# A change to a kernel

A Trainium2 kernel in Tile for eight cores. Each change is traced through the code before it is run; then its result is given, and at the end why.

## The inputs

From the reference program:

~~~python
kernel_name = 'mk_adj_preln_d4_adj_r2_6d8cc0'
~~~

The reference program's inputs, by name, type and shape, before any split over the cores:

~~~text
x: bfloat16 [64, 128, 64]
adj: bfloat16 [64, 128, 128]
L1_gnn_W1: bfloat16 [128, 192]
L1_gnn_b1: bfloat16 [192]
L1_gnn_W2: bfloat16 [192, 64]
L1_gnn_b2: bfloat16 [64]
L2_gnn_gamma: bfloat16 [64]
L2_gnn_beta: bfloat16 [64]
L2_gnn_W: bfloat16 [64, 64]
L2_gnn_b: bfloat16 [64]
L3_gnn_W: bfloat16 [64, 64]
L3_gnn_a: bfloat16 [128, 1]
~~~

## The kernel

This version passes the check below. Lines that stand in the diff are not repeated here, as marked.

~~~python
from concourse import mybir, bass
from concourse.kernels.custom_comms.mesh import tile_mesh_allgather_device
F32 = mybir.dt.float32
BF = mybir.dt.bfloat16
I32 = mybir.dt.int32
OP = mybir.AluOpType
AF = mybir.ActivationFunctionType
X = mybir.AxisListType.X
NG = 8
NP = 4
SHARD = ("core_a", "core_b", "hbm")
ALL = [list(range(8))]
CHUNKS = [
    [(0, 4, 128)],
    [(4, 4, 128)],
    [(8, 4, 128)],
    [(12, 4, 128)],
    [(16, 3, 92), (19, 4, 50)],
    [(23, 12, 16)],
]
def input_shard_spec():
    return {"x": (SHARD, None, None), "adj": (SHARD, None, None)}
def kernel(tc, ins, outs):
    nc = tc.nc
    V, S, G, T = nc.vector, nc.scalar, nc.gpsimd, nc.tensor
    goff = {}
    cw = []
    e = 0
    for ch in CHUNKS:
        c0 = e
        for (s0, ns, n) in ch:
            goff[s0] = e
            e += ns * n
        cw.append((c0, e - c0))
    E = e
    cnt = [sum(ns for ch in CHUNKS for (s0, ns, n) in ch if n > j) for j in range(128)]
    HS = [slice(0, 4), slice(4, 8)]
    with tc.tile_pool(name="c", bufs=1) as C, \
# ... lines 39 to 89 stand in the diff
        V.memset(c128[:], 128.0)
        inv128 = C.tile([128, 128], BF, name="inv128")
        V.memset(inv128[:], 1.0 / 128)
# ... lines 93 to 99 stand in the diff
        pidx = C.tile([128, 1], F32, name="pidx")
        G.iota(pidx[:], pattern=[[0, 1]], base=0, channel_multiplier=1, allow_small_or_imprecise_dtypes=True)
        iota = C.tile([128, 128], BF, name="iota")
        G.iota(iota[:], pattern=[[1, 128]], base=0, channel_multiplier=0, allow_small_or_imprecise_dtypes=True)
        niota = C.tile([128, 128], BF, name="niota")
        V.tensor_scalar(niota[:], iota[:], -1.0, None, OP.mult)
        tri = C.tile([128, 128], BF, name="tri")
        G.affine_select(out=tri[:], in_=ones[:], compare_op=OP.is_ge, fill=0.0, base=0,
                        pattern=[[1, 128]], channel_multiplier=-1)
        ncnt = C.tile([128, 128], BF, name="ncnt")
        j = 0
        while j < 128:
            k = j
            while k < 128 and cnt[k] == cnt[j]:
# ... lines 114 to 119 stand in the diff
            q = slice(64 * hh, 64 * hh + 64)
            G.tensor_copy(nwu[q, hh, :], wsum[q, 0:128])
            G.tensor_copy(nwu[q, 2, q], wsum[q, 128:192])
        b1f = C.tile([128, 2], F32, name="b1f")
        G.tensor_copy(b1f[:], cols[:, 0:2])
        nb1 = C.tile([128, 2], F32, name="nb1")
        G.tensor_scalar(nb1[:], cols[:, 0:2], -1.0, None, OP.mult)
        w2n = C.tile([128, 64], BF, name="w2n")
        G.tensor_scalar(w2n[:], w2s[:], -1.0, None, OP.mult)
        def big(name):
            return C.tile([128, NG, 128], BF, name=name)
        m, at, mt, ct, pt, pm, mtp, rt, mbias, ast, asc = [big(n) for n in
            ("m", "at", "mt", "ct", "pt", "pm", "mtp", "rt", "mbias", "ast", "asc")]
        nemp = C.tile([128, NP, 3, 128], BF, name="nemp")
        ohs = [C.tile([128, 4, E], BF, name="oh%d" % h) for h in range(2)]
        key = C.tile([128, NG], F32, name="key")
        d = C.tile([128, NG], F32, name="d")
        rdeg = C.tile([128, NG], F32, name="rdeg")
        lnd = C.tile([128, NG], F32, name="lnd")
        sd = C.tile([128, NG], F32, name="sd")
# ... lines 140 to 197 stand in the diff
            T.matmul(p[:], lhsT=ones[:], rhs=mtp[:, hs, :], start=True, stop=False)
            T.matmul(p[:], lhsT=inv128[:], rhs=ncnt[:].unsqueeze(1).to_broadcast([128, 4, 128]), start=False, stop=True)
            pv = p[:].rearrange("p (a t) k -> p a t k", t=2)
            S.activation(nemp[:, 2 * h:2 * h + 2, 0:2, :], pv, AF.Relu, scale=-1.0)
            for i in range(2):
                q = slice(64 * i, 64 * i + 64)
# ... lines 204 to 221 stand in the diff
                T.matmul(pc[:, i:i + 1], lhsT=at[:, 4 * h + i, :], rhs=ones[:, 0:1], start=True, stop=True)
# ... lines 223 to 240 stand in the diff
        S.copy(w1t[:], pw[:])
        pw = ps([128, 64])
        for hh in range(2):
            T.matmul(pw[64 * hh:64 * hh + 64, :], lhsT=w1t[:], rhs=w2s[:], start=True, stop=True)
# ... lines 245 to 256 stand in the diff
        resm = C.tile([128, 2, 128], BF, name="resm")
        KB = 16
        fmk = C.tile([128, KB * 256], BF, name="fmk")
        fnb = C.tile([128, 3, KB], BF, name="fnb")
        ft = C.tile([128, KB, 128], F32, name="ft")
        state = {}
        def setup(pr):
            gp = (2 * pr, 2 * pr + 1)
            hh = h1[pr // 2]
            l0 = (2 * pr) % 4
            pT = ps([128, 128], BF)
            T.transpose(pT[:], hh[:, l0:l0 + 2, :], ident[:])
            hT = W.tile([128, 128], BF, name="hT")
            S.copy(hT[:], pT[:])
            pX = ps([128, 128])
            for i in range(2):
                T.matmul(pX[64 * i:64 * i + 64, :], lhsT=hh[:, l0 + i, :], rhs=pm[:, gp[i], :], start=True, stop=True)
            xp = W.tile([128, 128], BF, name="xp")
            S.copy(xp[:], pX[:])
            pV = ps([128, 512])
            T.matmul(pV[:], lhsT=hT[:], rhs=wv[:], start=True, stop=True)
            nv = nva[:, pr]
            S.activation(nv.rearrange("p t h -> p (t h)"), pV[:, 0:384], AF.Copy, scale=-1.0)
            vw = W.tile([128, 2, 64], BF, name="vw")
            V.tensor_tensor(vw[:], bc[:, 0:1, :].to_broadcast([128, 2, 64]),
                            pV[:, 384:512].rearrange("p (g o) -> p g o", g=2), OP.subtract)
            pU = ps([128, 3, 128])
            for t in range(3):
                T.matmul(pU[:, t, :], lhsT=nwu[:, t, :], rhs=xp[:], start=True, stop=True)
# ... lines 286 to 298 stand in the diff
                G.dma_start(out=dnv[:], in_=nva[:, pr])
                G.memset(acc[:], 0.0)
                for k0 in range(0, 128, KB):
                    G.dma_start(out=fmk[:], in_=dmk[k0:k0 + KB, :, :].rearrange("k g r -> (k g r)").unsqueeze(0).to_broadcast([128, KB * 256]))
                    with nc.allow_non_contiguous_dma(reason="fallback columns"):
                        for i in range(2):
                            G.dma_start(out=fnb[:, i, :], in_=dnv[k0:k0 + KB, i, 0:128].rearrange("k h -> h k"))
                            G.dma_start(out=fnb[64 * i:64 * i + 64, 2, :], in_=dnv[k0:k0 + KB, i, 128:192].rearrange("k h -> h k"))
                    fm = fmk[:].rearrange("p (k g r) -> p k g r", g=2, r=128)
                    for t in range(3):
                        ub = nua[:, pr, t, :].unsqueeze(1).to_broadcast([128, KB, 128])
                        vb = fnb[:, t, :].unsqueeze(2).to_broadcast([128, KB, 128])
                        G.tensor_tensor(ft[:], vb, ub, OP.subtract)
                        G.tensor_scalar(ft[:], ft[:], 0.0, None, OP.max)
                        if t < 2:
                            G.tensor_tensor(ft[:], ft[:], vb, OP.subtract)
                            G.tensor_tensor(ft[:], ft[:], fm[:, :, t, :], OP.mult)
                        else:
                            for i in range(2):
                                q = slice(64 * i, 64 * i + 64)
                                G.tensor_tensor(ft[q], ft[q], fm[q, :, i, :], OP.mult)
                        w = KB
                        while w > 1:
                            w //= 2
                            G.tensor_tensor(ft[:, 0:w, :], ft[:, 0:w, :], ft[:, w:2 * w, :], OP.add)
                        G.tensor_tensor(acc[:, t, :], acc[:, t, :], ft[:, 0, :], OP.add)
                G.tensor_tensor(cr[:], cr[:], acc[:], OP.add)
        def main(pr, hooks):
            gp = (2 * pr, 2 * pr + 1)
# ... lines 328 to 334 stand in the diff
                T.matmul(R[64 * i:64 * i + 64, 0:ns, 0:n], lhsT=lhsT, rhs=rhs, start=first[i], stop=stop, skip_group_check=True)
                first[i] = False
            def blocks(ch, c0):
                for (s0, ns, n) in ch:
                    o = goff[s0] - c0
                    for b in range(0, ns, 4):
                        k = min(4, ns - b)
                        yield o + b * n, k, n
            for ci, ch in enumerate(CHUNKS):
                c0, w = cw[ci]
                pg0 = ps([128, 512])
                for i in range(2):
                    T.matmul(pg0[64 * i:64 * i + 64, 0:w], lhsT=nv[:, 0, 64 * i:64 * i + 64], rhs=oh[:, l0, c0:c0 + w], start=True, stop=True)
                pg1 = ps([128, 512])
                for i in range(2):
                    T.matmul(pg1[64 * i:64 * i + 64, 0:w], lhsT=nv[:, 1, 64 * i:64 * i + 64], rhs=oh[:, l0 + 1, c0:c0 + w], start=True, stop=True)
                pg2 = ps([128, 512])
                for i in range(2):
                    T.matmul(pg2[64 * i:64 * i + 64, 0:w], lhsT=nv[:, i, 128:192], rhs=oh[:, l0 + i, c0:c0 + w], start=True, stop=False, skip_group_check=True)
                for bi, (s0, ns, n) in enumerate(ch):
                    o = goff[s0] - c0
                    for i in range(2):
                        q = slice(64 * i, 64 * i + 64)
                        T.matmul(pg2[q, o:o + ns * n].rearrange("p (s n) -> p s n", s=ns), lhsT=nwu[:, 2, q],
                                 rhs=xp[:, 0:n].unsqueeze(1).to_broadcast([128, ns, n]), start=False, stop=True, skip_group_check=True)
                ty = TP.tile([128, 512], BF, name="ty")
                S.copy(ty[:, 0:w], pg1[:, 0:w])
                tz = TP.tile([128, 512], BF, name="tz")
                S.activation(tz[:, 0:w], pg2[:, 0:w], AF.Relu, bias=b1f[:, 1:2])
                tx = TP.tile([128, 512], BF, name="tx")
                for t, src, dst in ((0, pg0, tx), (1, ty, ty)):
                    for (s0, ns, n) in ch:
                        o = goff[s0] - c0
                        V.tensor_tensor(dst[:, o:o + ns * n].rearrange("p (s n) -> p s n", s=ns),
                                        src[:, o:o + ns * n].rearrange("p (s n) -> p s n", s=ns),
                                        nu[:, t, 0:n].unsqueeze(1).to_broadcast([128, ns, n]), OP.min)
                bl = list(blocks(ch, c0))
                v3 = lambda tl, o, k, n: tl[:, o:o + k * n].rearrange("p (s n) -> p s n", s=k)
                for (o, k, n) in bl:
                    red(0, w2n[:], v3(tx, o, k, n), k, n)
                    red(1, w2n[:], v3(ty, o, k, n), k, n)
                for (o, k, n) in bl:
                    for i in range(2):
# ... lines 378 to 389 stand in the diff
            for s in range(4):
                T.matmul(pO[:], lhsT=Rs[:, s, :], rhs=ident[:], start=(s == 0), stop=(s == 3))
            op_ = W.tile([128, 2, 64], BF, name="op")
            S.copy(op_[:], pO[:].rearrange("p (g o) -> p g o", g=2))
            pF = ps([128, 2, 64])
# ... lines 395 to 411 stand in the diff
        wl3 = C.tile([128, 2, 64], BF, name="wl3")
        s1b = C.tile([128, 2, 128], BF, name="s1b")
        s2b = C.tile([128, 2, 128], BF, name="s2b")
        wa = C.tile([128, 2], F32, name="wa")
        for t in (wl2, wl3, s1b, s2b):
            G.memset(t[:], 0.0)
        for t in range(2):
            junk = W.tile([128, 64], F32, name="junk")
            G.tensor_tensor(junk[:], wsm[:, 1, :], bc[:, 2 + t, :], OP.mult)
            V.reduce_sum(wa[:, t:t + 1], junk[:], axis=X)
        for hh in range(2):
            q = slice(64 * hh, 64 * hh + 64)
            G.tensor_copy(wl2[q, hh, :], wsm[q, 0, :])
# ... lines 425 to 456 stand in the diff
        tile_mesh_allgather_device(tc, sta[:], st[:], "R p f -> S p R f", replica_groups=ALL)
        qT = []
        for pr in range(NP):
            p = ps([128, 128])
            for i in range(2):
                q = slice(64 * i, 64 * i + 64)
                T.matmul(p[q, :], lhsT=h2[pr][:, i, :], rhs=ast[:, 2 * pr + i, :], start=True, stop=False)
                T.matmul(p[q, :], lhsT=h2[pr][:, i, :], rhs=ident[:], start=False, stop=True)
            t = W.tile([128, 128], BF, name="qT", bufs=NP)
            S.copy(t[:], p[:])
            qT.append(t)
        one1 = C.tile([1, 1], F32, name="one1")
        V.memset(one1[:], 1.0 / 8192)
        pb = ps([128, 2])
        for k in range(2):
            for r in range(8):
                for hh in range(2):
                    T.matmul(pb[64 * hh:64 * hh + 64, k:k + 1], lhsT=sta[:, r, 64 * k:64 * k + 64], rhs=one1[:],
                             start=(r == 0), stop=(r == 7), skip_group_check=True)
        bst = C.tile([128, 2], F32, name="bst")
        V.tensor_copy(bst[:], pb[:])
        msq = C.tile([128, 1], F32, name="msq")
        V.tensor_tensor(msq[:], bst[:, 0:1], bst[:, 0:1], OP.mult)
        bv = C.tile([128, 1], F32, name="bv")
        V.tensor_tensor(bv[:], bst[:, 1:2], msq[:], OP.subtract)
        br = C.tile([128, 1], F32, name="br")
        S.activation(br[:], bv[:], AF.Ln, bias=eps[:, 0:1])
        S.activation(br[:], br[:], AF.Exp, scale=-0.5)
        scl = C.tile([128, 1], F32, name="scl")
        V.tensor_tensor(scl[:], br[:], gb[:, 0:1], OP.mult)
        ms = C.tile([128, 1], F32, name="ms")
        V.tensor_tensor(ms[:], bst[:, 0:1], scl[:], OP.mult)
        sh = C.tile([128, 1], F32, name="sh")
        V.tensor_tensor(sh[:], gb[:, 1:2], ms[:], OP.subtract)
        wsc = C.tile([128, 2, 64], BF, name="wsc")
        V.tensor_scalar(wsc[:], wl2[:], scl[:, 0:1], None, OP.mult)
        shb = C.tile([128, 128], BF, name="shb")
        V.tensor_scalar(shb[0:64, :], ones[0:64, :], sh[0:64, 0:1], None, OP.mult)
        pcb = ps([128, 64])
        T.matmul(pcb[:], lhsT=shb[0:64, :], rhs=wsm[0:64, 0, :], start=True, stop=True)
        cb = C.tile([128, 64], BF, name="cb")
        V.tensor_tensor(cb[:], pcb[:], bc[:, 1, :], OP.add)
        x3 = C.tile([128, NG, 64], F32, name="x3")
        xo = C.tile([128, NG, 64], BF, name="xo")
        for pr in range(NP):
            gs = slice(2 * pr, 2 * pr + 2)
            p = ps([128, 2, 64])
            T.matmul(p[:], lhsT=qT[pr][:], rhs=wsc[:], start=True, stop=False, skip_group_check=True)
            for i in range(2):
                T.matmul(p[:, i, :], lhsT=ast[:, 2 * pr + i, :], rhs=cb[:], start=False, stop=False, skip_group_check=True)
                T.matmul(p[:, i, :], lhsT=ident[:], rhs=cb[:], start=False, stop=True, skip_group_check=True)
            lr = W.tile([128, 2, 64], F32, name="lr")
            S.activation(lr[:], p[:], AF.Relu, scale=0.99)
            V.scalar_tensor_tensor(lr[:], p[:], 0.01, lr[:], OP.mult, OP.add)
            V.tensor_tensor(x3[:, gs, :], lr[:], x2[:, gs, :], OP.add)
            h3 = ln(x3, gs, "3")
            pT = ps([128, 128], BF)
            T.transpose(pT[:], h3[:], ident[:])
            hT = W.tile([128, 128], BF, name="hT3")
            S.copy(hT[:], pT[:])
            pW = ps([128, 2, 64])
            T.matmul(pW[:], lhsT=hT[:], rhs=wl3[:], start=True, stop=True)
            wh = W.tile([128, 2, 64], BF, name="wh")
            S.copy(wh[:], pW[:])
            pZ = ps([128, 2, 128])
            T.matmul(pZ[:], lhsT=hT[:], rhs=s1b[:], start=True, stop=False, skip_group_check=True)
            for i in range(2):
                T.matmul(pZ[:, i, :], lhsT=s2b[:, i, :], rhs=hT[:], start=False, stop=False, skip_group_check=True)
            T.matmul(pZ[:], lhsT=ident[:], rhs=mbias[:, gs, :], start=False, stop=True, skip_group_check=True)
            mx = W.tile([128, 2], F32, name="mx")
            V.tensor_reduce(mx[:], pZ[:], axis=X, op=OP.max)
            nmx = W.tile([128, 2], F32, name="nmx")
            m2 = W.tile([128, 2], F32, name="m2")
            V.tensor_scalar(m2[:], mx[:], 0.2, None, OP.mult)
            V.tensor_tensor(nmx[:], m2[:], mx[:], OP.max)
            V.tensor_scalar(nmx[:], nmx[:], -1.0, None, OP.mult)
            lz = W.tile([128, 2, 128], F32, name="lz")
            S.activation(lz[:], pZ[:], AF.Relu, scale=0.8)
            V.scalar_tensor_tensor(lz[:], pZ[:], 0.2, lz[:], OP.mult, OP.add)
            pe = W.tile([128, 2, 128], BF, name="pe")
            rs = W.tile([128, 2], F32, name="rs")
            for i in range(2):
                S.activation(pe[:, i, :], lz[:, i, :], AF.Exp, bias=nmx[:, i:i + 1], accum_out=rs[:, i:i + 1])
            pP = ps([128, 2, 128], BF)
            for i in range(2):
                T.transpose(pP[:, i, :], pe[:, i, :], ident[:])
            pT_ = W.tile([128, 2, 128], BF, name="pTs")
            V.tensor_copy(pT_[:], pP[:])
            pY = ps([128, 2, 64])
            for i in range(2):
                T.matmul(pY[:, i, :], lhsT=pT_[:, i, :], rhs=wh[:, i, :], start=True, stop=True)
            ri = W.tile([128, 2], F32, name="ri")
            V.reciprocal(ri[:], rs[:])
            y = W.tile([128, 2, 64], F32, name="y")
            V.tensor_tensor(y[:], pY[:], ri[:].unsqueeze(2).to_broadcast([128, 2, 64]), OP.mult)
            ymin = W.tile([128, 2, 64], F32, name="ymin")
            V.tensor_scalar(ymin[:], y[:], 0.0, None, OP.min)
            ey = W.tile([128, 2, 64], F32, name="ey")
            S.activation(ey[:], ymin[:], AF.Exp)
            V.tensor_scalar(y[:], y[:], 0.0, -1.0, OP.max, OP.add)
            V.tensor_tensor(y[:], y[:], x3[:, gs, :], OP.add)
            V.tensor_tensor(xo[:, gs, :], y[:], ey[:], OP.add)
        every = C.tile([128, 8, NG * 64], BF, name="every")
        tile_mesh_allgather_device(tc, every[:], xo[:].rearrange("p g f -> p (g f)"), "R p f -> S p R f", replica_groups=ALL)
        out = outs[0]
        for r in range(0, 8, 4):
            eng = nc.sync if r == 0 else nc.scalar
            eng.dma_start(out=out[8 * r:8 * r + 32, :, :].rearrange("g j f -> j g f"),
                          in_=every[:, r:r + 4, :].rearrange("p r (g f) -> p (r g) f", g=NG))
~~~

## The check

Each version is built for the chip and then run in the instruction-level simulator with its race detector on. The run must end, and the outputs must be finite and agree with the reference within bounds. A version can fail by a data race, a semaphore race, a deadlock, NaN or inf, wrong values, a read of memory that it has not written, or a refusal by the build. The simulator fills memory that was never written with NaN and refuses most reads of bytes that still belong to an earlier tile. Tile gives a tile its slot at its first write; tiles of one tag take their slots in the order in which the code first writes them, while other ready work may be reordered; a deadlock over slots is found when the kernel is built. The race detector takes semaphore waits and drains, with what follows from them, as order. Queue order serves between TensorE's matmuls and transposes, except in the row-tile case below; on another engine it does not order a compute instruction's write after an earlier compute instruction's read, whatever the distance. It also counts as data races, when nothing orders them, two engines on one PSUM bank and 32-partition quadrant, reads included; two matmuls from different row tiles of one tiling mode into one bank and quadrant; and two Pool instructions in which different Q7 cores both read or both write the same 16 partitions, the cores being counted from each operand's start partition. A wait on an engine's compute instruction covers its earlier compute instructions. Most reads of SBUF or PSUM bytes last written under another tensor's name are refused, padding included.

## Change 1, to the kernel above

~~~diff
--- before.py
+++ after.py
@@ -39,51 +39,11 @@
             tc.tile_pool(name="w", bufs=2) as W, \
             tc.tile_pool(name="tp", bufs=4) as TP, \
             tc.tile_pool(name="dr", bufs=1, space=bass.MemoryType.DRAM) as DR, \
-            tc.psum_pool(name="ps", bufs=5) as PS, \
-            tc.psum_pool(name="st", bufs=1) as PST, \
+            tc.psum_pool(name="ps", bufs=6) as PS, \
             tc.psum_pool(name="pr", bufs=2) as PR:
         def ps(shape, dt=F32, tag="G"):
             return PS.tile(shape, dt, tag=tag, name="ps")
         S.preload_act_table_set("natural_log_exp_and_others")
-        wv = C.tile([128, 512], BF, name="wv")
-        V.memset(wv[:], 0.0)
-        a_sb = C.tile([128, NG, 128], BF, name="a_sb")
-        x0 = C.tile([128, NG, 64], BF, name="x0")
-        adj, xin = ins["adj"], ins["x"]
-        for h in range(2):
-            g = slice(4 * h, 4 * h + 4)
-            nc.sync.dma_start(out=a_sb[:, g, :], in_=adj[g, :, :].rearrange("g j k -> j g k"))
-        nc.scalar.dma_start(out=x0[:], in_=xin[:, :, :].rearrange("g j f -> j g f"))
-        w1d = ins["L1_gnn_W1"][:, :].rearrange("(t f) h -> f t h", t=2)
-        w1s = C.tile([128, 2, 192], BF, name="w1s")
-        nc.scalar.dma_start(out=w1s[0:64], in_=w1d)
-        nc.scalar.dma_start(out=w1s[64:128], in_=w1d)
-        for hh in range(2):
-            nc.sync.dma_start(out=wv[64 * hh:64 * hh + 64, 192 * hh:192 * hh + 192], in_=w1d[:, 1, :])
-        cols = C.tile([128, 4], BF, name="cols")
-        b1 = ins["L1_gnn_b1"]
-        col = lambda ap: ap.rearrange("(p o) -> p o", o=1)
-        w2s = C.tile([128, 64], BF, name="w2s")
-        w2c = C.tile([128, 2, 64], BF, name="w2c")
-        V.memset(w2c[:], 0.0)
-        bc = C.tile([128, 4, 64], BF, name="bc")
-        wsm = C.tile([128, 2, 64], BF, name="wsm")
-        with nc.allow_non_contiguous_dma(reason="parameter columns"):
-            nc.sync.dma_start(out=cols[:, 0:1], in_=col(b1[0:128]))
-            for hh in range(2):
-                nc.sync.dma_start(out=cols[64 * hh:64 * hh + 64, 1:2], in_=col(b1[128:192]))
-            nc.sync.dma_start(out=w2s[:], in_=ins["L1_gnn_W2"][0:128, :])
-            for hh in range(2):
-                nc.sync.dma_start(out=w2c[64 * hh:64 * hh + 64, hh, :], in_=ins["L1_gnn_W2"][128:192, :])
-            nc.sync.dma_start(out=bc[:, 0, :], in_=ins["L1_gnn_b2"][:].unsqueeze(0).to_broadcast([128, 64]))
-            nc.sync.dma_start(out=bc[:, 1, :], in_=ins["L2_gnn_b"][:].unsqueeze(0).to_broadcast([128, 64]))
-            nc.sync.dma_start(out=bc[:, 2:4, :], in_=ins["L3_gnn_a"][:, :].rearrange("(t f) o -> o t f", t=2).to_broadcast([128, 2, 64]))
-            for hh in range(2):
-                q = slice(64 * hh, 64 * hh + 64)
-                nc.sync.dma_start(out=cols[q, 2:3], in_=col(ins["L2_gnn_gamma"][:]))
-                nc.sync.dma_start(out=cols[q, 3:4], in_=col(ins["L2_gnn_beta"][:]))
-                nc.sync.dma_start(out=wsm[q, 0, :], in_=ins["L2_gnn_W"][:, :])
-                nc.sync.dma_start(out=wsm[q, 1, :], in_=ins["L3_gnn_W"][:, :])
         ones = C.tile([128, 128], BF, name="ones")
         V.memset(ones[:], 1.0)
         c128 = C.tile([128, 128], BF, name="c128")
@@ -93,7 +53,6 @@
         eps = C.tile([128, 1], F32, name="eps")
         V.memset(eps[:], 1e-5)
         nwu = C.tile([128, 3, 128], BF, name="nwu")
-        V.memset(nwu[:], 0.0)
         ident = C.tile([128, 128], BF, name="ident")
         G.affine_select(out=ident[:], in_=ones[:], compare_op=OP.is_equal, fill=0.0, base=0,
                         pattern=[[-1, 128]], channel_multiplier=1)
@@ -114,6 +73,45 @@
                 k += 1
             V.memset(ncnt[:, j:k], -float(cnt[j]))
             j = k
+        wv = C.tile([128, 512], BF, name="wv")
+        V.memset(wv[:], 0.0)
+        a_sb = C.tile([128, NG, 128], BF, name="a_sb")
+        x0 = C.tile([128, NG, 64], BF, name="x0")
+        adj, xin = ins["adj"], ins["x"]
+        nc.sync.dma_start(out=a_sb[:, 0:4, :], in_=adj[0:4, :, :].rearrange("g j k -> j g k"))
+        nc.sync.dma_start(out=x0[:], in_=xin[:, :, :].rearrange("g j f -> j g f"))
+        nc.sync.dma_start(out=a_sb[:, 4:8, :], in_=adj[4:8, :, :].rearrange("g j k -> j g k"))
+        w1d = ins["L1_gnn_W1"][:, :].rearrange("(t f) h -> f t h", t=2)
+        w1s = C.tile([128, 2, 192], BF, name="w1s")
+        nc.scalar.dma_start(out=w1s[0:64], in_=w1d)
+        nc.scalar.dma_start(out=w1s[64:128], in_=w1d)
+        for hh in range(2):
+            nc.sync.dma_start(out=wv[64 * hh:64 * hh + 64, 192 * hh:192 * hh + 192], in_=w1d[:, 1, :])
+        cols = C.tile([128, 4], BF, name="cols")
+        b1 = ins["L1_gnn_b1"]
+        col = lambda ap: ap.rearrange("(p o) -> p o", o=1)
+        w2s = C.tile([128, 64], BF, name="w2s")
+        w2c = C.tile([128, 2, 64], BF, name="w2c")
+        V.memset(w2c[:], 0.0)
+        V.memset(nwu[:], 0.0)
+        bc = C.tile([128, 4, 64], BF, name="bc")
+        wsm = C.tile([128, 2, 64], BF, name="wsm")
+        with nc.allow_non_contiguous_dma(reason="parameter columns"):
+            nc.sync.dma_start(out=cols[:, 0:1], in_=col(b1[0:128]))
+            for hh in range(2):
+                nc.sync.dma_start(out=cols[64 * hh:64 * hh + 64, 1:2], in_=col(b1[128:192]))
+            nc.sync.dma_start(out=w2s[:], in_=ins["L1_gnn_W2"][0:128, :])
+            for hh in range(2):
+                nc.sync.dma_start(out=w2c[64 * hh:64 * hh + 64, hh, :], in_=ins["L1_gnn_W2"][128:192, :])
+            nc.sync.dma_start(out=bc[:, 0, :], in_=ins["L1_gnn_b2"][:].unsqueeze(0).to_broadcast([128, 64]))
+            nc.sync.dma_start(out=bc[:, 1, :], in_=ins["L2_gnn_b"][:].unsqueeze(0).to_broadcast([128, 64]))
+            nc.sync.dma_start(out=bc[:, 2:4, :], in_=ins["L3_gnn_a"][:, :].rearrange("(t f) o -> o t f", t=2).to_broadcast([128, 2, 64]))
+            for hh in range(2):
+                q = slice(64 * hh, 64 * hh + 64)
+                nc.sync.dma_start(out=cols[q, 2:3], in_=col(ins["L2_gnn_gamma"][:]))
+                nc.sync.dma_start(out=cols[q, 3:4], in_=col(ins["L2_gnn_beta"][:]))
+                nc.sync.dma_start(out=wsm[q, 0, :], in_=ins["L2_gnn_W"][:, :])
+                nc.sync.dma_start(out=wsm[q, 1, :], in_=ins["L3_gnn_W"][:, :])
         wsum = C.tile([128, 192], BF, name="wsum")
         G.tensor_tensor(wsum[:], w1s[:, 0, :], w1s[:, 1, :], OP.add)
         for hh in range(2):
@@ -140,58 +138,70 @@
         nrd = C.tile([128, NG], F32, name="nrd")
         viol = C.tile([128, 2], F32, name="viol")
         x1 = C.tile([128, NG, 64], F32, name="x1")
-        def ln(xt, gs, name):
+        def ln_stages(xt, gs, name, res):
             n = gs.stop - gs.start
             s = W.tile([128, n], F32, tag="ln_s%d" % n, name="ln_s")
-            V.reduce_sum(s[:], xt[:, gs, :], axis=X)
             nm = W.tile([128, n], F32, tag="ln_m%d" % n, name="ln_m")
-            V.tensor_scalar(nm[:], s[:], -1.0 / 64, None, OP.mult)
             xc = W.tile([128, n, 64], F32, tag="ln_xc%d" % n, name="ln_xc")
-            V.tensor_tensor(xc[:], xt[:, gs, :], nm[:].unsqueeze(2).to_broadcast([128, n, 64]), OP.add)
             sq = W.tile([128, n, 64], F32, tag="ln_sq%d" % n, name="ln_sq")
-            S.activation(sq[:], xc[:], AF.Square, scale=0.125)
             v = W.tile([128, n], F32, tag="ln_v%d" % n, name="ln_v")
-            V.reduce_sum(v[:], sq[:], axis=X)
             r = W.tile([128, n], F32, tag="ln_r%d" % n, name="ln_r")
-            S.activation(r[:], v[:], AF.Ln, bias=eps[:, 0:1])
-            S.activation(r[:], r[:], AF.Exp, scale=-0.5)
             h = W.tile([128, n, 64], BF, tag="ln_h" + name, name="ln_h", bufs=NG // n)
-            V.scalar_tensor_tensor(h[:], xc[:], 0.0, r[:].unsqueeze(2).to_broadcast([128, n, 64]), OP.max, OP.mult)
-            return h
+            res.append(h)
+            def a():
+                V.reduce_sum(s[:], xt[:, gs, :], axis=X)
+                V.tensor_scalar(nm[:], s[:], -1.0 / 64, None, OP.mult)
+                V.tensor_tensor(xc[:], xt[:, gs, :], nm[:].unsqueeze(2).to_broadcast([128, n, 64]), OP.add)
+                S.activation(sq[:], xc[:], AF.Square, scale=0.125)
+            def b():
+                V.reduce_sum(v[:], sq[:], axis=X)
+                S.activation(r[:], v[:], AF.Ln, bias=eps[:, 0:1])
+                S.activation(r[:], r[:], AF.Exp, scale=-0.5)
+            def c():
+                V.scalar_tensor_tensor(h[:], xc[:], 0.0, r[:].unsqueeze(2).to_broadcast([128, n, 64]), OP.max, OP.mult)
+            return a, b, c
+        def ln(xt, gs, name):
+            res = []
+            for f in ln_stages(xt, gs, name, res):
+                f()
+            return res[0]
+        h0 = [None, None]
         h1 = [None, None]
-        pA = []
-        for h in range(2):
+        pk = [None, None]
+        def s_tr(h):
             p = ps([128, 4, 128], BF)
             for i in range(4):
                 T.transpose(p[:, i, :], a_sb[:, 4 * h + i, :], ident[:])
-            pA.append(p)
-        def struct_a(h):
-            hs = HS[h]
-            V.tensor_scalar(mt[:, hs, :], pA[h][:], 0.0, None, OP.is_gt)
-            S.copy(at[:, hs, :], pA[h][:])
+            V.tensor_scalar(mt[:, HS[h], :], p[:], 0.0, None, OP.is_gt)
+            S.copy(at[:, HS[h], :], p[:])
+        def s_m(h):
+            V.tensor_scalar(m[:, HS[h], :], a_sb[:, HS[h], :], 0.0, None, OP.is_gt)
+        def s_pre(h):
+            pk[h] = ps([128, 4, 128])
+            T.matmul(pk[h][:], lhsT=inv128[:], rhs=niota[:].unsqueeze(1).to_broadcast([128, 4, 128]), start=True, stop=False)
+        def s_key(h):
             pc = ps([128, 2, 4])
             for i in range(4):
                 T.matmul(pc[:, 0, i:i + 1], lhsT=mt[:, 4 * h + i, :], rhs=c128[:, 0:1], start=True, stop=True)
-            V.tensor_scalar(key[:, hs], pc[:, 0, :], pidx[:, 0:1], None, OP.subtract)
-            p = ps([128, 4, 128])
-            T.matmul(p[:], lhsT=c128[:], rhs=mt[:, hs, :], start=True, stop=False)
-            T.matmul(p[:], lhsT=inv128[:], rhs=niota[:].unsqueeze(1).to_broadcast([128, 4, 128]), start=False, stop=True)
-            V.tensor_tensor(ct[:, hs, :], p[:], key[:, hs].unsqueeze(2).to_broadcast([128, 4, 128]), OP.is_lt)
+            T.matmul(pk[h][:], lhsT=c128[:], rhs=mt[:, HS[h], :], start=False, stop=True)
+            V.tensor_scalar(key[:, HS[h]], pc[:, 0, :], pidx[:, 0:1], None, OP.subtract)
+        def s_ct(h):
+            V.tensor_tensor(ct[:, HS[h], :], pk[h][:], key[:, HS[h]].unsqueeze(2).to_broadcast([128, 4, 128]), OP.is_lt)
+        def s_pm(h):
             pc2 = ps([128, 4])
             for i in range(4):
                 T.matmul(pc2[:, i:i + 1], lhsT=ct[:, 4 * h + i, :], rhs=ones[:, 0:1], start=True, stop=True)
-            V.tensor_tensor(pm[:, hs, :], iota[:].unsqueeze(1).to_broadcast([128, 4, 128]),
+            V.tensor_tensor(pm[:, HS[h], :], iota[:].unsqueeze(1).to_broadcast([128, 4, 128]),
                             pc2[:].unsqueeze(2).to_broadcast([128, 4, 128]), OP.is_equal)
-        def struct_b(h):
-            hs = HS[h]
-            V.tensor_scalar(m[:, hs, :], a_sb[:, hs, :], 0.0, None, OP.is_gt)
+        def s_mtp(h):
             p = ps([128, 4, 128])
             for i in range(4):
                 T.matmul(p[:, i, :], lhsT=m[:, 4 * h + i, :], rhs=pm[:, 4 * h + i, :], start=True, stop=True)
-            S.copy(mtp[:, hs, :], p[:])
+            S.copy(mtp[:, HS[h], :], p[:])
+        def s_rt(h):
             p = ps([128, 4, 128])
-            T.matmul(p[:], lhsT=tri[:], rhs=mtp[:, hs, :], start=True, stop=True)
-            V.tensor_tensor(rt[:, hs, :], p[:], mtp[:, hs, :], OP.mult)
+            T.matmul(p[:], lhsT=tri[:], rhs=mtp[:, HS[h], :], start=True, stop=True)
+            V.tensor_tensor(rt[:, HS[h], :], p[:], mtp[:, HS[h], :], OP.mult)
         def struct_c(h):
             hs = HS[h]
             p = ps([128, 4, 128])
@@ -204,18 +214,19 @@
                 S.activation(nemp[q, 2 * h:2 * h + 2, 2, :], pv[q, :, i, :], AF.Relu, scale=-1.0)
             junk = W.tile([1, 512], BF, name="junkv")
             S.activation(junk[:], p[0:1].rearrange("p a k -> p (a k)"), AF.Relu, accum_out=viol[0:1, h:h + 1])
+            G.tensor_copy(rsum[0:1, h:h + 1], viol[0:1, h:h + 1])
             p = ps([128, 4, 128], BF)
             for i in range(4):
                 T.transpose(p[:, i, :], pm[:, 4 * h + i, :], ident[:])
             S.copy(pt[:, hs, :], p[:])
-        def onehot(h, lo, hi):
+        def onehot(h, lo, hi, eng=None):
             for ch in CHUNKS:
                 for (s0, ns, n) in ch:
                     for i in range(ns):
                         if lo <= s0 + i < hi:
                             o = goff[s0] + i * n
-                            V.tensor_scalar(ohs[h][:, :, o:o + n], rt[:, HS[h], 0:n], float(s0 + i + 1), None, OP.is_equal)
-        def lay0(h):
+                            (eng or V).tensor_scalar(ohs[h][:, :, o:o + n], rt[:, HS[h], 0:n], float(s0 + i + 1), None, OP.is_equal)
+        def degrees(h):
             hs = HS[h]
             pc = ps([128, 4])
             for i in range(4):
@@ -223,18 +234,38 @@
             V.tensor_copy(d[:, hs], pc[:])
             V.tensor_scalar(rdeg[:, hs], d[:, hs], 1.0, None, OP.max)
             V.reciprocal(rdeg[:, hs], rdeg[:, hs])
+        def lay0(h):
+            hs = HS[h]
             p = ps([128, 4, 64])
             for i in range(4):
                 T.matmul(p[:, i, :], lhsT=at[:, 4 * h + i, :], rhs=h0[h][:, i, :], start=True, stop=True)
             V.tensor_tensor(x1[:, hs, :], p[:], rdeg[:, hs].unsqueeze(2).to_broadcast([128, 4, 64]), OP.mult)
             V.tensor_tensor(x1[:, hs, :], x1[:, hs, :], x0[:, hs, :], OP.add)
-        h0 = [None, None]
-        struct_a(0)
-        h0[0] = ln(x0, HS[0], "0")
-        struct_b(0)
-        lay0(0)
-        h1[0] = ln(x1, HS[0], "1")
-        onehot(0, 0, 8)
+        EN = mybir.EngineType
+        with tc.manual_schedule(engines={EN.DVE, EN.Activation, EN.PE}):
+            s_pre(0)
+            s_tr(0)
+            r0, r1 = [], []
+            la, lb, lc = ln_stages(x0, HS[0], "0", r0)
+            la()
+            s_m(0)
+            s_key(0)
+            s_ct(0)
+            lb()
+            s_pm(0)
+            lc()
+            h0[0] = r0[0]
+            degrees(0)
+            s_mtp(0)
+            lay0(0)
+            la, lb, lc = ln_stages(x1, HS[0], "1", r1)
+            la()
+            s_rt(0)
+            lb()
+            onehot(0, 0, 4)
+            lc()
+            h1[0] = r1[0]
+            onehot(0, 4, 10)
         pw = ps([128, 64], BF)
         T.transpose(pw[:], w1s[0:64, 1, 0:128], ident[0:64, 0:64])
         w1t = C.tile([128, 64], BF, name="w1t")
@@ -245,12 +276,10 @@
         for hh in range(2):
             q = slice(64 * hh, 64 * hh + 64)
             S.copy(wv[q, 384 + 64 * hh:448 + 64 * hh], pw[q, :])
-        struct_c(0)
-        onehot(0, 8, 35)
         x2 = C.tile([128, NG, 64], F32, name="x2")
         nva = C.tile([128, NP, 2, 192], BF, name="nva")
         nua = C.tile([128, NP, 3, 128], BF, name="nua")
-        rsum = C.tile([128, 1], I32, name="rsum")
+        rsum = C.tile([128, 2], I32, name="rsum")
         dmk = DR.tile([128, 2, 128], BF, name="dmk")
         dnv = DR.tile([128, 2, 192], BF, name="dnv")
         acc = C.tile([128, 3, 128], F32, name="acc")
@@ -286,13 +315,10 @@
             nu = nua[:, pr]
             S.activation(nu[:, 0:2, :], pU[:, 0:2, :], AF.Identity, bias=nb1[:, 0:1], scale=-1.0)
             S.activation(nu[:, 2, :], pU[:, 2, :], AF.Identity, bias=nb1[:, 1:2], scale=-1.0)
-            cr = W.tile([128, 3, 128], BF, name="cr")
-            V.scalar_tensor_tensor(cr[:], nu, 0.0, nemp[:, pr], OP.min, OP.mult)
-            fallback(pr, cr)
-            state[pr] = (xp, vw, cr)
+            state[pr] = (xp, vw)
         def fallback(pr, cr):
             gs = slice(2 * pr, 2 * pr + 2)
-            with tc.If(rv > 0):
+            with tc.If(rvs[pr // 2] > 0):
                 G.tensor_tensor(resm[:], rt[:, gs, :], ncnt[:].unsqueeze(1).to_broadcast([128, 2, 128]), OP.add)
                 G.tensor_scalar(resm[:], resm[:], 0.0, None, OP.is_gt)
                 G.dma_start(out=dmk[:], in_=resm[:])
@@ -328,7 +354,7 @@
             oh = ohs[pr // 2]
             l0 = (2 * pr) % 4
             nv, nu = nva[:, pr], nua[:, pr]
-            xp, vw, cr = state[pr]
+            xp, vw = state[pr]
             R = PR.tile([128, 4, 128], F32, tag="R", name="R")
             first = [True, True]
             def red(i, lhsT, rhs, ns, n, stop=False):
@@ -378,12 +404,22 @@
                         red(i, w2c[:, i, :], v3(tz, o, k, n), k, n)
                 if ci in hooks:
                     hooks[ci]()
+            cr = W.tile([128, 3, 128], BF, name="cr")
+            V.scalar_tensor_tensor(cr[:], nu, 0.0, nemp[:, pr], OP.min, OP.mult)
+            fallback(pr, cr)
             for i in range(2):
                 red(i, vw[:, i, :], mtp[:, gp[i], :].unsqueeze(1), 1, 128)
             for i in range(2):
                 red(i, w2s[:], cr[:, i, :].unsqueeze(1), 1, 128)
             for i in range(2):
                 red(i, w2c[:, i, :], cr[:, 2, :].unsqueeze(1), 1, 128, stop=True)
+            state[pr] = R
+        h2 = [None] * NP
+        hst = C.tile([128, NG, 64], BF, name="hst")
+        def finish(pr):
+            R = state[pr]
+            gp = (2 * pr, 2 * pr + 1)
+            gs = slice(2 * pr, 2 * pr + 2)
             Rs = W.tile([128, 4, 128], BF, name="Rs")
             S.copy(Rs[:], R[:])
             pO = ps([128, 128])
@@ -395,17 +431,36 @@
             for i in range(2):
                 T.matmul(pF[:, i, :], lhsT=pt[:, gp[i], :], rhs=op_[:, i, :], start=True, stop=True)
             V.tensor_tensor(x2[:, 2 * pr:2 * pr + 2, :], pF[:], x1[:, 2 * pr:2 * pr + 2, :], OP.add)
-        h0[1] = ln(x0, HS[1], "0")
-        struct_a(1)
-        struct_b(1)
-        struct_c(1)
-        V.tensor_tensor(rsum[0:1, :], viol[0:1, 0:1], viol[0:1, 1:2], OP.add)
-        rv = G.value_load(rsum[0:1, 0:1], min_val=0, max_val=65536)
+            h2[pr] = ln(x2, gs, "2")
+            S.square(hst[:, gs, :], h2[pr][:])
+        rvs = [None, None]
+        def second_half_a():
+            h0[1] = ln(x0, HS[1], "0")
+            s_pre(1)
+            s_tr(1)
+            s_m(1)
+            s_key(1)
+            s_ct(1)
+            s_pm(1)
+            degrees(1)
+            s_mtp(1)
+        def second_half_b():
+            lay0(1)
+            h1[1] = ln(x1, HS[1], "1")
+            s_rt(1)
+        def c0():
+            struct_c(0)
+            rvs[0] = G.value_load(rsum[0:1, 0:1], min_val=0, max_val=65536)
+        def c1():
+            struct_c(1)
+            rvs[1] = G.value_load(rsum[0:1, 1:2], min_val=0, max_val=65536)
+        def h00():
+            onehot(0, 10, 35)
+            c0()
         setup(0)
-        lay0(1)
-        h1[1] = ln(x1, HS[1], "1")
-        main(0, {2: lambda: setup(1), 1: lambda: onehot(1, 0, 8)})
-        main(1, {1: lambda: onehot(1, 8, 35), 2: lambda: setup(2)})
+        main(0, {0: h00, 1: second_half_a, 2: lambda: setup(1), 3: second_half_b})
+        onehot(1, 14, 35, G)
+        main(1, {0: lambda: finish(0), 1: lambda: onehot(1, 0, 14), 2: c1, 3: lambda: setup(2)})
         gb = C.tile([128, 2], F32, name="gb")
         G.tensor_copy(gb[:], cols[:, 2:4])
         wl2 = C.tile([128, 2, 64], BF, name="wl2")
@@ -425,32 +480,27 @@
             G.tensor_copy(wl3[q, hh, :], wsm[q, 1, :])
             G.tensor_scalar(s1b[q, hh, :], ones[q, :], wa[q, 0:1], None, OP.mult)
             G.tensor_scalar(s2b[q, hh, :], ones[q, :], wa[q, 1:2], None, OP.mult)
+        G.tensor_scalar(mbias[:], m[:], 1.0, 9e15, OP.subtract, OP.mult)
         S.activation(lnd[:], d[:], AF.Ln)
         S.activation(sd[:], lnd[:], AF.Exp, scale=0.5)
         S.activation(nrd[:], lnd[:], AF.Exp, scale=-0.5)
         V.tensor_scalar(nrd[:], nrd[:], -1.0, None, OP.mult)
-        main(2, {2: lambda: setup(3)})
-        main(3, {})
-        G.tensor_scalar(mbias[:], m[:], 1.0, 9e15, OP.subtract, OP.mult)
         G.tensor_tensor(asc[:], a_sb[:], sd[:].unsqueeze(2).to_broadcast([128, NG, 128]), OP.mult)
-        for h in HS:
-            p = ps([128, 4, 128], BF)
-            for i in range(4):
-                T.transpose(p[:, i, :], asc[:, h.start + i, :], ident[:])
-            for i in range(4):
-                g = h.start + i
-                S.activation(ast[:, g, :], p[:, i, :], AF.Copy, scale=nrd[:, g:g + 1])
-        hst = C.tile([128, NG, 2, 64], BF, name="hst")
-        h2 = [None] * NP
+        def ast_prep():
+            for h in range(2):
+                p = ps([128, 4, 128], BF)
+                for i in range(4):
+                    T.transpose(p[:, i, :], asc[:, 4 * h + i, :], ident[:])
+                V.tensor_tensor(ast[:, HS[h], :], p[:], nrd[:, HS[h]].unsqueeze(2).to_broadcast([128, 4, 128]), OP.mult)
+        main(2, {0: lambda: finish(1), 1: ast_prep, 2: lambda: setup(3)})
+        main(3, {0: lambda: finish(2)})
+        finish(3)
         pst = PR.tile([1, 128], F32, tag="R", name="pst")
         for pr in range(NP):
-            gs = slice(2 * pr, 2 * pr + 2)
-            h2[pr] = ln(x2, gs, "2")
-            G.tensor_copy(hst[:, gs, 0, :], h2[pr][:])
-            S.square(hst[:, gs, 1, :], h2[pr][:])
             for i in range(2):
                 g = 2 * pr + i
-                T.matmul(pst[:], lhsT=ones[:, 0:1], rhs=hst[:, g, :, :], start=(g == 0), stop=(g == NG - 1))
+                T.matmul(pst[:, 0:64], lhsT=ones[:, 0:1], rhs=h2[pr][:, i, :], start=(g == 0), stop=(g == NG - 1), skip_group_check=True)
+                T.matmul(pst[:, 64:128], lhsT=ones[:, 0:1], rhs=hst[:, g, :], start=False, stop=(g == NG - 1), skip_group_check=True)
         st = C.tile([1, 128], F32, name="st")
         S.copy(st[:], pst[:])
         sta = C.tile([1, 8, 128], F32, name="sta")
~~~

### Trace

1. The diff, hunk by hunk.
 - Pools: `ps` goes from 5 to 6 banks, the `st` pool is dropped, `pr` stays at 2. Loads move below the constants; the x0 load goes to the sync queue; the `nwu` memset moves down.
 - `ln` is split into `ln_stages`; `struct_a/b` become `s_tr, s_m, s_pre, s_key, s_ct, s_pm, s_mtp, s_rt`. `struct_c` gains a Pool copy into `rsum`. `onehot` gains an engine argument. `degrees` leaves `lay0`.
 - The first half runs inside `tc.manual_schedule` over DVE, Activation and PE. `rsum` becomes [128, 2].
 - `cr` and `fallback` move from `setup` to the end of `main`, with `rvs[pr // 2]`. The tail of `main` becomes `finish`, which also makes h2 and squares.
 - Hooks are rearranged. `mbias`, `asc` and `ast` move earlier, and `ast` is scaled on VectorE.
 - `hst` is [128, NG, 64]; `pst` is built by two matmuls per graph.

2. PSUM space. 6 + 2 = 8 banks per partition, each tile at most 2 KiB ([128, 4, 128] F32 is 2048 bytes). PSUM has 8 banks, so it fits. `pst = PR.tile(... tag="R")` takes a `pr` slot, and the printed code never uses PST. Closed.

3. Moved constants and loads. Does anything read `nwu` before its memset? `V.memset(nwu[:], 0.0)` stands before `G.tensor_copy(nwu[q, hh, :], ...)`. `ident`, `iota`, `tri` and `ncnt` use no input. `wv` is memset and then written by DMA, as named accesses of one tile. Every first read of `a_sb` and `x0` comes later. All writers precede readers.

4. Split accumulation of `pk`. `s_pre(0)` writes the full [128, 512] with start=True, stop=False; `s_key` adds `c128` × `mt` with stop=True. Between them come transposes and the `pc` matmuls. Could one clear the written bits of `pk`? A first matmul clears only the bank of its own output, and those tiles live in other banks, so `pk` keeps its partial. The sum -k + 128·count is exact in fp32 in either order. `s_ct` reads after stop.

5. Slots in the manual block. In PE program order tag G goes `pk`, the transposes, `pc`, `pc2`, the degrees' `pc`, `s_mtp`'s p: six slots. The seventh, `lay0`'s p, needs a release. `pk` is last read by `s_ct`, and the transposes by `mt` and `at`; all stand earlier in DVE and ACT order. Every engine follows program order, so each wait points backward. For W, tags such as `ln_xc4` have two slots: the "0" norm ends at `lc()` before the "1" norm's `la()`. `h0[0] = r0[0]` precedes `lay0(0)`, and `degrees(0)` gives `rdeg` first. No cycle.

6. One-hots of half 0. Written: 0–3, 4–9 in the block, then 10–34 in `h00`, hook 0 of `main(0)`. Chunk 0 reads slots 0–3 (columns 0–511). Chunk 1 reads 4–7; chunk 2 reads 8–11, traced after hook 0; the last chunk reads 23–34. `23 + 12 = 35` matches hi. Each is written before its read.

7. One-hots of half 1. `onehot(1, 14, 35, G)` runs after `main(0)`, reading `rt[:, 4:8]`, which `s_rt(1)` writes in hook 3 of `main(0)`. `onehot(1, 0, 14)` runs in hook 1 of `main(1)`. Together they cover 0–34, and `main(2)` is the first reader of `ohs[1]`; `main(1)` reads `ohs[0]`. Operands on Pool are SBUF, starting at partition 0, so core k keeps 16k..16k+15 for this work. The Pool and DVE column ranges are disjoint. Closed.

8. `nemp`, `cr` and the If. `struct_c(0)` writes `nemp[:, 0:2]` in hook 0 of `main(0)`; `cr` reads `nemp[:, 0]` after chunk 5. `main(1)` reads pair 1. `c1` in hook 2 of `main(1)` writes pairs 2 and 3 before `main(2)`. `rvs[0]` is set in `c0` before `fallback(0)`, `rvs[1]` in `c1` before `fallback(2)`. `rsum[0:1, h:h + 1]` is written by Pool from `viol[0:1, h:h + 1]` before the `value_load` of the same column, and `rsum` exists before either call. The R group is open across the If; TensorE bits survive, since the If body holds only Pool work and its DMAs, and SBUF and DRAM tiles. Inside, `acc` is memset before it is read.

9. R slots with the late `finish`. Tag R: R0 slot 0, R1 slot 1, R2 slot 0, R3 slot 1, `pst` slot 0. R2's first write, chunk 0 of `main(2)`, needs R0 read: `finish(0)` is in hook 0 of `main(1)`. R3 needs `finish(1)`, in hook 0 of `main(2)`. `pst` needs `finish(2)`, in hook 0 of `main(3)`. All readers stand earlier, so no wait is circular. `state[0]` holds (xp, vw), then R, and each is read in its own phase. `finish` reads `pt`: half 0 from `c0`, half 1 from `c1`, both earlier.

10. W tiles across the longer lives. `xp` and `vw` of pair 2 (hook 3 of `main(1)`) reuse pair 0's slots, last read in `main(0)`. Pair 3 is written in hook 2 of `main(2)`, after pair 1's last read in `main(1)`. `ln_h2` has 2·4/2 = 4 buffers, so all four h2 survive until the qT loop.

11. `pst`. For g = 0: cols 0–63 with start=True, then cols 64–127 with start=False. Does the second add R2's stale data? The Trainium skill's PSUM page states that a first matmul clears bits over the whole 2 KiB bank in the quadrants written, and that a later matmul without it overwrites where a bit is clear. Output partition 0 lies in quadrant 0 for both, so cols 64–127 are overwritten at g = 0. For g = 4 and g = 7 both bits are set and both accumulate. Could the second go first? It reads `hst[:, 0, :]`, which `S.square` makes from `h2[0]`, the operand of the first; the first is ready earlier and traced earlier, and TensorE matmuls complete in program order. Layout sum | square matches the `64 * k` slices read from `sta`.

12. `ast`. `V.tensor_tensor(ast[:, HS[h], :], p[:], nrd...)` has one PSUM input, read as bf16, and an SBUF output: legal for VectorE. `d` is complete after `degrees(1)`, so `lnd`, `sd`, `nrd` and `asc` precede `ast_prep` in hook 1 of `main(2)`. `mbias` reads both halves of `m`, written by then. Values are unchanged apart from rounding.

13. Weighing. No fault followed from the steps. The riskiest new access is `pst[:, 64:128]` with start=False in a reused bank, closed by `start=(g == 0)` on the matmul before it, whose clear spans the bank. What remains open is the builder's treatment of `tc.manual_schedule`; in program order the block has no cycle. Forecast: it passes.

Verdict before the run: it passes the check (chance of passing: 79 in 100).

### Result

The version passed the check.

## Why change 1 passed

A near version read memory that it had not written, or went out of bounds:

~~~text
concourse.bass_interp.WorkerFailure: Worker process crashed during simulation: 1 (exit code 1), 2 (exit code 1), 3 (exit code 1), 4 (exit code 1), 5 (exit code 1), 6 (exit code 1), 7 (exit code 1), 8 (exit code 1)
Worker 1 raised RuntimeError: Attempt to read data for sbuf tensor nemp_195 (id: 41) accessed memory that's uninitialized
(The other workers' errors are in this exception's `raised`, and on stderr.)
~~~

From that version to this one:

~~~diff
--- before.py
+++ after.py
@@ -316,7 +316,5 @@
             S.activation(nu[:, 0:2, :], pU[:, 0:2, :], AF.Identity, bias=nb1[:, 0:1], scale=-1.0)
             S.activation(nu[:, 2, :], pU[:, 2, :], AF.Identity, bias=nb1[:, 1:2], scale=-1.0)
-            cr = W.tile([128, 3, 128], BF, name="cr")
-            V.scalar_tensor_tensor(cr[:], nu, 0.0, nemp[:, pr], OP.min, OP.mult)
-            state[pr] = (xp, vw, cr)
+            state[pr] = (xp, vw)
         def fallback(pr, cr):
             gs = slice(2 * pr, 2 * pr + 2)
@@ -357,5 +355,5 @@
             l0 = (2 * pr) % 4
             nv, nu = nva[:, pr], nua[:, pr]
-            xp, vw, cr = state[pr]
+            xp, vw = state[pr]
             R = PR.tile([128, 4, 128], F32, tag="R", name="R")
             first = [True, True]
@@ -407,4 +405,6 @@
                 if ci in hooks:
                     hooks[ci]()
+            cr = W.tile([128, 3, 128], BF, name="cr")
+            V.scalar_tensor_tensor(cr[:], nu, 0.0, nemp[:, pr], OP.min, OP.mult)
             fallback(pr, cr)
             for i in range(2):
~~~

The place most easily broken is the order between `nemp` and `cr`. `setup(0)` is called before `main(0, {0: h00, ...})`, and only `h00` calls `c0`, whose `struct_c(0)` holds the activations that write `nemp[:, 2 * h:2 * h + 2, ...]`. In the near version `setup` itself ran `V.scalar_tensor_tensor(cr[:], nu, 0.0, nemp[:, pr], OP.min, OP.mult)`, so pair 0's read was traced ahead of any write of `nemp`. Tile orders a read after writes traced before it, so nothing could hold that read back; the simulator named the tensor: "sbuf tensor nemp_195 ... uninitialized". The rule is the message's and the stated check's.

In the passing version the same line stands in `main`, after the chunk loop and its hooks. Pairs 0 and 1 then follow `c0` in hook 0 of `main(0)`. Pairs 2 and 3 follow `c1` in hook 2 of `main(1)`; `setup(2)`, in hook 3 of that same phase, also comes after it, so in the near version only pair 0's read stood before its write. `fallback` stands after `cr` too, so `rvs[pr // 2]` is set before the If reads it. In the kernel before the change, `struct_c(0)` and `struct_c(1)` both preceded `setup(0)`, which protected the read inside `setup`.

On a chip. No chip run of this version is shown, and a pass in the simulator leaves that open.

The trace in hindsight. The forecast was right. Step 8 decided it: it places the write of `nemp[:, 0:2]` in hook 0 of `main(0)` and the read for `cr` after chunk 5, the very order the near version lacked. Step 13 ranks `pst[:, 64:128]` as the riskiest access; step 11's reasons for it hold, but the near run shows `nemp` as the place that broke. Recounted: six tag-G tiles before `lay0`, slots 0–34 covered in both halves, four `ln_h2` buffers. The pass settles the doubt over `tc.manual_schedule` for this build. The slot count of step 5 rests on the printed block; `struct_c` is called outside it.

To carry over. When producers move from a prologue into hooks of a later phase, check for every consumer left in an earlier setup routine that its read is traced after the hook that writes the part of the tile it reads.
